# Moving the W1 low-part split and the folded MLP bias between engines and to later points in the schedule

A Trainium2 kernel in raw Bass, reviewed for correctness before it was run.

## The reference

~~~python
import numpy as np
import jax
import jax.numpy as jnp
def _softmax(x, axis=-1):
    return jax.nn.softmax(x, axis=axis)
def _gelu(x):
    return jax.nn.gelu(x, approximate=True)
def _silu(x):
    return jax.nn.silu(x)
def _sigmoid(x):
    return jax.nn.sigmoid(x)
def _layernorm(x, axis=-1, eps=1e-05):
    m = jnp.mean(x, axis=axis, keepdims=True)
    v = jnp.var(x, axis=axis, keepdims=True)
    return (x - m) / jnp.sqrt(v + eps)
def _scatter_add(tgt, idx, src, axis=0):
    return tgt.at[idx].add(src)
def _segment_sum(src, seg, n):
    return jax.ops.segment_sum(src, seg, n)
kernel_name = 'mk_xattn_ffn_d1_seqx_r8_70d7e3'
def setup_inputs(seed: int=0):
    np.random.seed(seed)
    _w = jnp.asarray
    def _rec_inputs():
        import jax
        import jax.numpy as jnp
        _rk = jax.random.key(seed)
        x = -0.0003929 + 0.9999 * jax.random.normal(jax.random.fold_in(_rk, 1), (128, 64, 128), jnp.float32)
        _lenS = 64 - jax.random.randint(jax.random.fold_in(_rk, 7), (128,), 0, max(1, 64 // 4) + 1, jnp.int32)
        _lenS2 = 64 - jax.random.randint(jax.random.fold_in(_rk, 8), (128,), 0, max(1, 64 // 4) + 1, jnp.int32)
        _ctx_1024P = jax.random.normal(jax.random.fold_in(_rk, 11), (128, 16, 128), jnp.float32)
        _ctx_1024c = jax.random.dirichlet(jax.random.fold_in(_rk, 511), 0.3 * jnp.ones((16,), jnp.float32), (128, 64))
        _ctx_1024t = jnp.einsum('bsk,bkd->bsd', _ctx_1024c, _ctx_1024P)
        _ctx_1024t = _ctx_1024t * jax.lax.rsqrt(jnp.mean(jnp.square(_ctx_1024t)) + 1e-12) * 0.953939
        ctx_1024 = 2.81802e-05 + 1.00001 * (_ctx_1024t + 0.3 * jax.random.normal(jax.random.fold_in(_rk, 611), (128, 64, 128), jnp.float32))
        return (x, ctx_1024)
    x, ctx_1024 = _rec_inputs()
    def _L0_xattn_setup():
        import jax, jax.numpy as jnp
        import numpy as np
        EPS = 1e-08
        LN_EPS = 1e-05
        def _layernorm(x, g, b):
            mu = jnp.mean(x, axis=-1, keepdims=True)
            var = jnp.var(x, axis=-1, keepdims=True)
            return (x - mu) * jax.lax.rsqrt(var + LN_EPS) * g + b
        def _prob(x):
            x = jnp.tanh(x) * 0.499 + 0.5
            return jnp.clip(x / (jnp.sum(x, axis=-1, keepdims=True) + EPS), EPS)
        key = jax.random.key(seed)
        ks = jax.random.split(key, 8)
        B, N, D = (8, 256, 128)
        H = 4 * D
        s = 0.02
        return {'q': jax.random.normal(ks[0], (B, N, D), jnp.float32), 'k': jax.random.normal(ks[1], (B, N, D), jnp.float32), 'v': jax.random.normal(ks[2], (B, N, D), jnp.float32), 'W_diff': jax.random.normal(ks[3], (D, D), jnp.float32) * s, 'b_diff': jnp.zeros((D,), jnp.float32), 'ln_g': jnp.ones((D,), jnp.float32), 'ln_b': jnp.zeros((D,), jnp.float32), 'W1': jax.random.normal(ks[4], (H, D), jnp.float32) * s, 'b1': jnp.zeros((H,), jnp.float32), 'W2': jax.random.normal(ks[5], (D, H), jnp.float32) * s, 'b2': jnp.zeros((D,), jnp.float32)}
    _L0_xattn_all = _L0_xattn_setup()
    _L0_xattn_in = {k: v for k, v in _L0_xattn_all.items() if k in ('W_diff', 'b_diff', 'ln_g', 'ln_b', 'W1', 'b1', 'W2', 'b2')}
    del _L0_xattn_all
    def _L0_ffn_setup():
        import jax, jax.numpy as jnp
        import numpy as np
        FP8_MAX = 448.0
        SCALE = 1.0
        _FP8_DTYPE = getattr(jnp, 'float8_e4m3fn', jnp.float16)
        def quantize_e4m3(t, scale):
            return jnp.clip(t / scale, -FP8_MAX, FP8_MAX).astype(_FP8_DTYPE)
        key = jax.random.key(seed)
        kx, kw = jax.random.split(key)
        B, N, C, F = (8, 512, 128, 128)
        x = jax.random.normal(kx, (B, N, C), dtype=jnp.float32)
        weight = jax.random.normal(kw, (F, C), dtype=jnp.float32) * 0.02
        bias = jnp.zeros((F,), dtype=jnp.float32)
        return {'x': x, 'weight': weight, 'bias': bias}
    _L0_ffn_all = _L0_ffn_setup()
    _L0_ffn_in = {k: v for k, v in _L0_ffn_all.items() if k in ('weight', 'bias')}
    del _L0_ffn_all
    return {'x': x, 'ctx_1024': ctx_1024, 'L0_xattn_W_diff': _L0_xattn_in['W_diff'], 'L0_xattn_b_diff': _L0_xattn_in['b_diff'], 'L0_xattn_ln_g': _L0_xattn_in['ln_g'], 'L0_xattn_ln_b': _L0_xattn_in['ln_b'], 'L0_xattn_W1': _L0_xattn_in['W1'], 'L0_xattn_b1': _L0_xattn_in['b1'], 'L0_xattn_W2': _L0_xattn_in['W2'], 'L0_xattn_b2': _L0_xattn_in['b2'], 'L0_ffn_weight': _L0_ffn_in['weight'], 'L0_ffn_bias': _L0_ffn_in['bias']}
def reference(x, ctx_1024, L0_xattn_W_diff, L0_xattn_b_diff, L0_xattn_ln_g, L0_xattn_ln_b, L0_xattn_W1, L0_xattn_b1, L0_xattn_W2, L0_xattn_b2, L0_ffn_weight, L0_ffn_bias):
    import jax
    import jax.numpy as jnp
    def _L0_xattn_ref(q, k, v, W_diff, b_diff, ln_g, ln_b, W1, b1, W2, b2):
        import jax, jax.numpy as jnp
        import numpy as np
        EPS = 1e-08
        LN_EPS = 1e-05
        def _layernorm(x, g, b):
            mu = jnp.mean(x, axis=-1, keepdims=True)
            var = jnp.var(x, axis=-1, keepdims=True)
            return (x - mu) * jax.lax.rsqrt(var + LN_EPS) * g + b
        def _prob(x):
            x = jnp.tanh(x) * 0.499 + 0.5
            return jnp.clip(x / (jnp.sum(x, axis=-1, keepdims=True) + EPS), EPS)
        D = q.shape[-1]
        q_prob = _prob(q)
        k_prob = _prob(k)
        log_ratio = jnp.log(q_prob) - jnp.log(k_prob)
        sid = jnp.einsum('bnd,bmd->bnm', q_prob - k_prob, log_ratio)
        sid_sim = -sid
        attn = jax.nn.softmax(sid_sim / D ** 0.5, axis=-1)
        attn_feat = jnp.einsum('bnm,bmd->bnd', attn, v)
        f_diff = (v - attn_feat) @ W_diff.T + b_diff + q
        h = _layernorm(f_diff, ln_g, ln_b)
        mlp = jax.nn.gelu(h @ W1.T + b1, approximate=False) @ W2.T + b2
        out = mlp + f_diff
        return _layernorm(out, ln_g, ln_b)
    def _L0_ffn_ref(x, weight, bias):
        import jax, jax.numpy as jnp
        import numpy as np
        FP8_MAX = 448.0
        SCALE = 1.0
        _FP8_DTYPE = getattr(jnp, 'float8_e4m3fn', jnp.float16)
        def quantize_e4m3(t, scale):
            return jnp.clip(t / scale, -FP8_MAX, FP8_MAX).astype(_FP8_DTYPE)
        B, N, C = x.shape
        x2d = x.reshape(B * N, C)
        x_mat = quantize_e4m3(x2d, SCALE).astype(jnp.float16)
        w_mat = quantize_e4m3(weight, SCALE).astype(jnp.float16)
        out2d = (x_mat @ w_mat.T).astype(jnp.float32) * (SCALE * SCALE)
        out2d = out2d + bias
        return out2d.reshape(B, N, -1)
    x = x + _L0_xattn_ref(_layernorm(x, axis=-1), ctx_1024, ctx_1024, L0_xattn_W_diff, L0_xattn_b_diff, L0_xattn_ln_g, L0_xattn_ln_b, L0_xattn_W1, L0_xattn_b1, L0_xattn_W2, L0_xattn_b2)
    x = x + _L0_ffn_ref(_layernorm(x, axis=-1), L0_ffn_weight, L0_ffn_bias)
    return x
_drawn_inputs = setup_inputs
def setup_inputs(seed=0):
    import zlib
    import numpy as np
    out = dict(_drawn_inputs(seed))
    spreads = {'L0_xattn_b_diff': (0.0, 0.1),
     'L0_xattn_ln_g': (1.0, 0.2),
     'L0_xattn_ln_b': (0.0, 0.1),
     'L0_xattn_b1': (0.0, 0.735),
     'L0_xattn_b2': (0.0, 0.1),
     'L0_ffn_bias': (0.0, 0.1)}
    factors = {}
    for name, (base, spread) in spreads.items():
        noise = np.random.default_rng([zlib.crc32(name.encode()), seed]).standard_normal(out[name].shape)
        drawn = base * np.exp(spread * noise) if base else spread * noise
        out[name] = jnp.asarray(drawn.astype(out[name].dtype))
    for name, factor in factors.items():
        out[name] = (out[name] * factor).astype(out[name].dtype)
    return out
~~~

## The kernel before

This version passed the check below.

Parts that the change does not touch are left out, as marked.

~~~python
from contextlib import ExitStack
import concourse.bass as bass
from concourse import mybir
F32 = mybir.dt.float32
F32R = mybir.dt.float32r
BF16 = mybir.dt.bfloat16
F16 = mybir.dt.float16
F8 = mybir.dt.float8e4
ALU = mybir.AluOpType
ACT = mybir.ActivationFunctionType
AX = mybir.AxisListType
P = 128
LN_EPS = 1e-5
PROB_EPS = 1e-8
TANH_GAIN, TANH_SHIFT = 0.499, 0.5
E4M3FN_MAX = 448.0
E4M3_SAFE = 128.0
class Chunk:
    def __init__(self, half, odd, lag, chunks):
        self.n = 2 * half + (odd - lag)
        self.pair = half + (odd - lag) // 2
        self.buf = (odd - lag) % 2
        self.live = not isinstance(half, int) or 0 <= self.n < chunks
def wait(eng, sem, count):
    if isinstance(count, int) and count <= 0:
        return
    eng.wait_ge(sem, count)
def is_chunk(k, n):
    return isinstance(k.n, int) and k.n == n
def run_steps(eng, chunks, last_lag, step):
# ... lines 31 to 38 left out
def xattn_ffn_kernel(nc, x, ctx_in, W_diff, b_diff, ln_g, ln_b, W1, b1, W2, b2, Wf, bf, out):
    B, S, D = x.shape
    HID = W1.shape[0]
    HB = HID // P
    assert D == P and 2 * S == P
    T = B * S // P
    G = 4
    C = G * D
    NC = T // G
    EPW = 256
# ... lines 49 to 51 left out
    with ExitStack() as ctx:
        def sb(name, shape, dt=F32):
            return ctx.enter_context(nc.sbuf_tensor(name, shape, dt))
        def sem(name):
            return ctx.enter_context(nc.semaphore(name))
        bank = [ctx.enter_context(nc.psum_tensor(f"bank{i}", [P, 512], F32)) for i in range(8)]
        X = sb("X", [P, T * D])
        TQK = sb("TQK", [P, 2 * T * D])
        TQ = TQK[:, 0:T * D]
        TK = TQK[:, T * D:2 * T * D]
        F = sb("F", [P, T * D])
        PV = sb("PV", [P, T * (D + 1)])
        SUM = sb("SUM", [P, 2 * T])
        SUMQ, SUMK = SUM[:, 0:T], SUM[:, T:2 * T]
        NORM = sb("NORM", [P, 2 * T])
        RNORM = sb("RNORM", [P, 2 * T])
        GAINQ = sb("GAINQ", [P, T])
        GAINK = sb("GAINK", [P, T])
        HALFK = sb("HALFK", [P, T])
        SHIFT = sb("SHIFT", [P, T])
        NRATIO = sb("NRATIO", [P, T])
        LRATIO = sb("LRATIO", [P, T])
        VARF = sb("VARF", [P, T])
        RSTDF = sb("RSTDF", [P, T])
# ... lines 76 to 79 left out
        WdT = sb("WdT", [P, D])
        W1h = sb("W1h", [P, HID], F32R)
        W1l = sb("W1l", [P, HID], F32R)
        b1c = sb("b1c", [P, HB])
        b1_raw = sb("b1_raw", [P, HB])
        W2T = sb("W2T", [P, HB * D])
        Wf_raw = sb("Wf_raw", [P, D])
        Wf8 = sb("Wf8", [P, D], F8)
# ... lines 88 to 91 left out
        row_mean = sb("row_mean", [P, 1])
        g_col = sb("g_col", [P, 1])
        b_col = sb("b_col", [P, 1])
        LN_c = sb("LN_c", [P, 4 * C])
        ctx_c = LN_c[:, 0:2 * C]
        q_c = sb("q_c", [P, 2 * C])
        vT_c = sb("vT_c", [P, 2 * C])
        diff_c, dT_c = q_c, vT_c
        lT_c = sb("lT_c", [P, 2 * C])
        E_c = sb("E_c", [P, 2 * C])
        hTh = sb("hTh", [P, 2 * C], F32R)
        hTl = sb("hTl", [P, 2 * C], F32R)
        xstat = sb("xstat", [P, 2 * G * 6])
        xmv = sb("xmv", [P, 2 * G * 2])
        xgap = sb("xgap", [P, 2 * G])
        xvar = sb("xvar", [P, 2 * G])
        xrstd = sb("xrstd", [P, 2 * G])
        nrden = sb("nrden", [P, 2 * G])
        sso = sb("sso", [P, 2 * G])
        ovar = sb("ovar", [P, 2 * G])
        orstd = sb("orstd", [P, 2 * G])
        hid_c = TQ[:, 0:2 * HB * C]
        h_c = q_c
        x1_c = vT_c
        xq_c = ctx_c[:, 0:C // 2].bitcast(F8)
        xqT_c = ctx_c[:, C:2 * C].bitcast(BF16)
        r16_c = LN_c[:, 2 * C:3 * C].bitcast(F16)
        Wd_raw = E_c[:, 0:D]
        W1_raw, W1u = LN_c[:, 2 * C:2 * C + HB * D], LN_c[:, 3 * C:3 * C + HID]
        W2_raw, W1g = lT_c[:, 0:HID], lT_c[:, C:C + HID]
        wq = [SUM[:, :], NORM[:, :], RNORM[:, :]]
        centre = E_c[:, D:2 * D]
        VT_B, P_B = (bank[0], bank[7]), (bank[1], bank[2])
        D_B, L_B, S_B, EP_B = bank[2], bank[3], (bank[4], bank[7]), ((bank[5], bank[6]), (bank[0], bank[1]))
        M1_B, M2_B, HT_B, XQ_B, FF_B = (bank[0], bank[1]), (bank[2], bank[3]), bank[4], bank[5], bank[6]
        def chunk(t, k, width=C):
            return t[:, bass.ds(k.n * width, width)] if not isinstance(k.n, int) else t[:, k.n * width:(k.n + 1) * width]
        def buf(t, k, width=C):
            return t[:, k.buf * width:(k.buf + 1) * width]
        def tile(t, k, i):
            return t[:, k.buf * C + i * D:k.buf * C + (i + 1) * D]
        def tanh_both(k):
            sides = TQK[:, :].rearrange("p (s c) -> p s c", s=2)
            at = k.n * C
            return sides[:, :, bass.ds(at, C)] if not isinstance(at, int) else sides[:, :, at:at + C]
        def ln_tile(side, k, i):
            at = (2 * k.buf + side) * C + i * D
            return LN_c[:, at:at + D]
        def tiles(ap):
            return ap.rearrange("p (t d) -> p t d", d=D)
        def per_tile(t, k, i=0, n=G):
# ... lines 143 to 156 left out
        wd_in, bd_in, bd_ready, rows_in, w_in, wf_in, consts = sem("wd_in"), sem("bd_in"), sem("bd_ready"), sem("rows_in"), sem("w_in"), sem("wf_in"), sem("consts")
        rows_ready, wd_ps, wd_sb, w_ps, w_sb = (
            sem("rows_ready"), sem("wd_ps"), sem("wd_sb"), sem("w_ps"), sem("w_sb"))
        b1_ps, w_done, wf_step, wf_q, wf_ps, wf_sb, fb_ready, e_zero = (
            sem("b1_ps"), sem("w_done"), sem("wf_step"), sem("wf_q"), sem("wf_ps"), sem("wf_sb"),
            sem("fb_ready"), sem("e_zero"))
        x_in = [sem(f"x_in{i}") for i in range(2)]
# ... lines 164 to 187 left out
        q_norms, shift_ready, nratio_ready, b1_ready = (
            sem("q_norms"), sem("shift_ready"), sem("nratio_ready"), sem("b1_ready"))
        CONSTS = 8
        K_NORM_STEPS = 3
        EARLY = NC - 2
        block = ctx.enter_context(nc.Block())
        @block.sync
        def _(sp):
# ... lines 196 to 203 left out
            sp.dma_start(W1_raw.rearrange("p (j d) -> p j d", d=D),
                         W1.rearrange("(j p) d -> p j d", p=P)).then_inc(w_in, 16)
            sp.dma_start(W2_raw, W2).then_inc(w_in, 16)
            sp.dma_start(g_col[:, :], ln_g.unsqueeze(1), allow_slow_non_contiguous=True).then_inc(w_in, 16)
            sp.dma_start(b_col[:, :], ln_b.unsqueeze(1), allow_slow_non_contiguous=True).then_inc(w_in, 16)
            sp.dma_start(b1_raw[:, :], b1.rearrange("(j p) -> p j", p=P),
                         allow_slow_non_contiguous=True).then_inc(w_in, 16)
            for n in range(2, 4):
                load(Chunk(n // 2, n % 2, 0, NC))
# ... lines 213 to 226 left out
        def _(pool):
# ... lines 228 to 231 left out
            pool.memset(pow_c[:, :], -0.5).then_inc(consts, 1)
            pool.wait_ge(consts, 3)
            pool.tensor_scalar(centre, ident[:, :], -1.0 / D, None, ALU.add).then_inc(consts, 1)
            pool.memset(eps_c[:, :], LN_EPS).then_inc(consts, 1)
            pool.tensor_copy(ident8[:, :], ident[:, :], saturate=False).then_inc(consts, 1)
            pool.memset(half_c[:, :], TANH_SHIFT).then_inc(consts, 1)
            pool.memset(PV[:, :].rearrange("p (t w) -> p t w", w=D + 1)[:, :, D:D + 1], -1.0).then_inc(consts, 1)
            def phase1(at):
                k = at(0)
                if k.live:
                    pool.wait_ge(x_var, k.n + 1)
                    wait(pool, q_ready, k.n - 1)
                    pool.tensor_tensor(buf(xrstd, k, G), buf(xvar, k, G), pow_c[:, :], ALU.pow).then_inc(x_rstd, 1)
                k = at(1)
                if k.live:
                    pool.wait_ge(q_ready, k.n + 1)
                    pool.tensor_tensor(tiles(chunk(F, k)), tiles(buf(q_c, k)), over_tiles(bd_r),
                                       ALU.add).then_inc(qb_ready, 1)
                if is_chunk(k, 2):
                    pool.wait_ge(w_ps, 1)
                    pool.memset(E_c[:, :], 0.0).then_inc(e_zero, 1)
                    pool.wait_ge(w_sb, 1)
                    pool.tensor_tensor(W1l[:, :], W1g, W1h[:, :].bitcast(F32), ALU.subtract).then_inc(w_done, 1)
            pool.wait_ge(bd_ready, 1)
            run_steps(pool, NC, 1, phase1)
            def phase2(at):
                k = at(0)
                if k.live:
                    wait(pool, dT_ps, k.n - 1)
                    if is_chunk(k, 1):
                        pool.wait_ge(tanh_q, NC)
                    pool.tensor_tensor(tiles(buf(diff_c, k)), tiles(chunk(TK, k)),
                                       over_features(per_tile(GAINK, k)), ALU.mult).then_inc(kscaled, 1)
                    pool.wait_ge(kscaled, k.n + 1)
                    if is_chunk(k, 0):
                        pool.wait_ge(shift_ready, 1)
                    pool.tensor_tensor(tiles(buf(diff_c, k)), tiles(buf(diff_c, k)),
                                       over_features(per_tile(SHIFT, k)), ALU.add).then_inc(kpart, 1)
                    pool.tensor_tensor(tiles(chunk(X, k)), tiles(chunk(X, k)), over_tiles(b_r),
                                       ALU.add).then_inc(xb_ready, 1)
            pool.wait_ge(k_norms, K_NORM_STEPS)
            pool.wait_ge(tanh_q, NC - 1)
            run_steps(pool, NC, 0, phase2)
            n = [0]
# ... lines 276 to 283 left out
            link(pool.tensor_copy(wq[1], Wf8[:, :]))
            link(pool.tensor_scalar(wq[2], wq[0], 0.5, None, ALU.mult))
            link(pool.tensor_copy(Wf8[:, :], wq[2], saturate=False))
            link(pool.tensor_copy(wq[2], Wf8[:, :]))
            link(pool.tensor_scalar(wq[2], wq[2], 2.0, None, ALU.mult))
            link(pool.tensor_tensor(wq[0], wq[0], wq[0], ALU.mult))
            link(pool.tensor_scalar(wq[0], wq[0], E4M3_SAFE * E4M3_SAFE, None, ALU.is_gt))
            link(pool.tensor_tensor(wq[2], wq[2], wq[1], ALU.subtract))
            link(pool.tensor_tensor(wq[2], wq[2], wq[0], ALU.mult))
            pool.tensor_tensor(wq[1], wq[1], wq[2], ALU.add).then_inc(wf_q, 1)
            def phase3(at):
                k = at(2)
                if k.live:
                    pool.wait_ge(ovar_ready, k.n + 1)
                    wait(pool, xn_ready, k.n - 1)
                    pool.tensor_tensor(buf(ovar, k, G), buf(sso, k, G), eps_c[:, :], ALU.add).then_inc(oeps_ready, 1)
                    pool.wait_ge(oeps_ready, k.n + 1)
                    pool.tensor_tensor(buf(orstd, k, G), buf(ovar, k, G), pow_c[:, :], ALU.pow).then_inc(orstd_ready, 1)
                k = at(6)
                if k.live:
                    pool.wait_ge(r16_ready, k.n + 1)
                    pool.wait_ge(x1b_ready, k.n + 1)
                    pool.tensor_tensor(chunk(F, k), buf(r16_c, k), chunk(F, k), ALU.add).then_inc(y_ready, 1)
                k = at(4)
                if k.live:
                    pool.wait_ge(x1_ready, k.n + 1)
                    pool.tensor_tensor(tiles(chunk(F, k)), tiles(buf(x1_c, k)), over_tiles(bf_r),
                                       ALU.add).then_inc(x1b_ready, 1)
                k = at(0)
                if k.live:
                    pool.wait_ge(h_ready, k.n + 1)
                    pool.tensor_tensor(tiles(chunk(F, k)), tiles(chunk(F, k)), over_tiles(b2_r),
                                       ALU.add).then_inc(fb_ready, 1)
                k = at(3)
                if k.live:
# ... lines 319 to 324 left out
        def _(act):
            act.dma_start(Wd_raw, W_diff).then_inc(wd_in, 16)
            act.dma_start(bd_r, b_diff.unsqueeze(0).broadcast_to([P, D])).then_inc(bd_in, 16)
            act.wait_ge(wd_ps, 1)
            act.activation(WdT[:, :], bank[6][:, 0:D], ACT.Copy).then_inc(wd_sb, 1)
            def phase1(at):
                k = at(0)
# ... lines 332 to 336 left out
                    last.then_inc(tanh_k, 1)
                    act.wait_ge(vT_ps, k.n + 1)
                    wait(act, P_ps, k.n - 1)
                    act.activation(buf(vT_c, k), VT_B[k.buf][:, :], ACT.Copy).then_inc(vT_sb, 1)
                k = at(1)
                if k.live:
                    act.wait_ge(P_ps, k.n + 1)
                    if is_chunk(k, 0):
                        act.wait_ge(consts, CONSTS)
                    act.activation(pv_chunk(k), tiles(P_B[k.buf][:, :]), ACT.Copy).then_inc(P_sb, 1)
                k = at(2)
                if k.live:
                    act.wait_ge(q_ready, k.n + 1)
                    for i in range(G):
                        last = act.activation(all_tile(TQ, k, i), tile(q_c, k, i), ACT.Tanh,
                                              accum_out=per_tile(SUMQ, k, i, 1))
                    last.then_inc(tanh_q, 1)
                if is_chunk(k, 0):
                    act.wait_ge(w_ps, 1)
                    act.wait_ge(w_in, 16 * 5)
                    act.activation(W1u, bank[3][:, :], ACT.Copy)
                    act.activation(W1g, bank[3][:, :], ACT.Identity, scale=g_col[:, 0:1])
                    act.activation(W1h[:, :], bank[3][:, :], ACT.Identity, scale=g_col[:, 0:1])
                    act.activation(W2T[:, :], bank[4][:, :], ACT.Copy).then_inc(w_sb, 1)
            run_steps(act, NC, 2, phase1)
            act.preload_act_table_set("natural_log_exp_and_others")
            def f_rstd(start, end):
                cols = slice(start * G, end * G)
                act.wait_ge(fvar_ready, end)
                act.activation(VARF[:, cols], VARF[:, cols], ACT.Ln, bias=eps_c[:, 0:1]).then_inc(fln_ready, 1)
                act.wait_ge(fln_ready, 1 if start == 0 else 2)
                act.activation(RSTDF[:, cols], VARF[:, cols], ACT.Exp, scale=-0.5).then_inc(frstd, 1)
            def phase2(at):
                k = at(0)
                if k.live:
                    wait(act, lr_ready, k.n - 1)
                    wait(act, lT_ps, k.n - 1)
                    act.activation(LN_c[:, k.buf * 2 * C:(k.buf + 1) * 2 * C].rearrange("p (s c) -> p s c", s=2),
                                   tanh_both(k), ACT.Ln, bias=half_c[:, 0:1], scale=TANH_GAIN).then_inc(ln_ready, 1)
                if is_chunk(k, 0):
                    act.wait_ge(nratio_ready, 1)
                    act.activation(LRATIO[:, :], NRATIO[:, :], ACT.Ln).then_inc(lratio, 1)
                k = at(2)
                if k.live:
                    act.wait_ge(s_ps, k.n + 1)
                    wait(act, ep_ps, k.n - 1)
                    for h in range(2):
                        rows_h = slice(h * S, (h + 1) * S)
                        last = act.activation(tiles(buf(E_c, k))[rows_h, :, rows_h],
                                              tiles(S_B[k.buf][:, :])[rows_h, :, rows_h],
                                              ACT.Exp, scale=-float(D) ** -0.5)
                    last.then_inc(e_ready, 1)
                k = at(1)
                if k.live:
# ... lines 391 to 393 left out
                    act.wait_ge(lT_ps, k.n + 1)
                    act.activation(buf(lT_c, k), L_B[:, :], ACT.Copy).then_inc(lT_sb, 1)
                k = at(3)
                if k.live:
                    act.wait_ge(f_ready, k.n + 1)
                    for i in range(G):
                        last = act.activation(all_tile(TK, k, i), all_tile(F, k, i), ACT.Square,
                                              scale=float(D) ** -0.5, accum_out=per_tile(VARF, k, i, 1))
                    last.then_inc(fvar_ready, 1)
                if is_chunk(k, EARLY - 1):
                    f_rstd(0, EARLY)
            act.wait_ge(w_done, 1)
            act.wait_ge(b1_ready, 1)
            act.wait_ge(e_zero, 1)
            run_steps(act, NC, 3, phase2)
            f_rstd(EARLY, NC)
            act.preload_act_table_set("gelu_and_others")
            act.wait_ge(wf_ps, 1)
            act.activation(WfT[:, :], bank[7][:, 0:D], ACT.Copy).then_inc(wf_sb, 1)
            def phase3(at):
                h, m, o, q = at(0), at(1), at(2), at(5)
                def gelu(j):
                    if m.live:
                        act.wait_ge(m1_ps, HB * m.n + (j + 1))
                        if j == 0:
                            wait(act, m2_ps, m.n - 1)
                        act.activation(buf(hid_c, m, HB * C)[:, j * C:(j + 1) * C], M1_B[j % 2][:, :], ACT.Gelu,
                                       bias=b1c[:, j:j + 1]).then_inc(gelu_ready, 1)
                gelu(0)
                gelu(1)
                if h.live:
                    act.wait_ge(hT_ps, h.n + 1)
                    wait(act, m1_ps, HB * (h.n - 1))
                    act.activation(buf(hTh, h), HT_B[:, :], ACT.Copy).then_inc(hi_ready, 1)
                if o.live:
                    act.wait_ge(o_ready, o.n + 1)
                    wait(act, oeps_ready, o.n - 1)
                    for i in range(G):
                        last = act.activation(all_tile(TK, o, i), all_tile(F, o, i), ACT.Square,
                                              scale=float(D) ** -0.5,
                                              accum_out=sso[:, o.buf * G + i:o.buf * G + i + 1])
                    last.then_inc(ovar_ready, 1)
# ... lines 436 to 446 left out
        def _(dve):
            def centre_row(row, steps_before):
                n = steps_before
                dve.tensor_reduce(row_mean[:, :], row, AX.X, ALU.add).then_inc(row_step, 1)
                dve.wait_ge(row_step, n + 1)
                dve.tensor_scalar(row_mean[:, :], row_mean[:, :], 1.0 / D, None, ALU.mult).then_inc(row_step, 1)
                dve.wait_ge(row_step, n + 2)
                return dve.tensor_scalar(row, row, row_mean[:, :], None, ALU.subtract)
            dve.wait_ge(bd_in, 16)
            centre_row(bd_r, 0).then_inc(bd_ready, 1)
            def stats_terms(k, taken, halves):
# ... lines 458 to 460 left out
                dve.wait_ge(taken, k.n + 1)
                dve.tensor_tensor(mv, st[:, :, 1:3], st[:, :, 4:6], ALU.add)
                dve.tensor_tensor(gap, st[:, :, 1], st[:, :, 4], ALU.subtract).then_inc(halves, 1)
            def stats_halves(k, halves, terms):
                mv = xmv[:, k.buf * G * 2:(k.buf + 1) * G * 2].rearrange("p (t s) -> p t s", s=2)
                gap = buf(xgap, k, G)
                dve.wait_ge(halves, k.n + 1)
                dve.scalar_tensor_tensor(out=gap, in0=gap, scalar=0.25, in1=gap, op0=ALU.mult, op1=ALU.mult)
                dve.tensor_scalar(mv[:, :, 1], mv[:, :, 1], 1.0 / D, LN_EPS, ALU.mult, ALU.add)
                dve.tensor_scalar(mv[:, :, 0], mv[:, :, 0], 0.5, None, ALU.mult).then_inc(terms, 1)
            def stats_var(k, terms, done):
                mv = xmv[:, k.buf * G * 2:(k.buf + 1) * G * 2].rearrange("p (t s) -> p t s", s=2)
                dve.wait_ge(terms, k.n + 1)
                dve.tensor_tensor(buf(xvar, k, G), buf(xgap, k, G), mv[:, :, 1], ALU.add).then_inc(done, 1)
            def k_side_norms():
                dve.wait_ge(tanh_k, NC)
                dve.tensor_scalar(NORM[:, T:2 * T], SUMK, TANH_GAIN, TANH_SHIFT * D + PROB_EPS,
                                  ALU.mult, ALU.add).then_inc(k_norms, 1)
                dve.wait_ge(k_norms, 1)
                dve.reciprocal(RNORM[:, T:2 * T], NORM[:, T:2 * T]).then_inc(k_norms, 1)
                dve.wait_ge(k_norms, 2)
                dve.tensor_scalar(GAINK[:, :], RNORM[:, T:2 * T], -TANH_GAIN, None, ALU.mult)
                dve.tensor_scalar(HALFK[:, :], RNORM[:, T:2 * T], TANH_SHIFT, None, ALU.mult).then_inc(k_norms, 1)
            def phase1(at):
                s, q, r = at(0), at(1), at(3)
                if s.live:
                    dve.wait_ge(x_in[s.buf], 16 * (s.pair + 1))
                    for i in range(G):
                        last = dve.bn_stats(xstat[:, (s.buf * G + i) * 6:(s.buf * G + i + 1) * 6], all_tile(X, s, i))
                    last.then_inc(x_bn, 1)
                if r.live:
                    dve.wait_ge(qb_ready, r.n + 1)
                    dve.wait_ge(P_sb, r.n + 1)
                    dve.tensor_tensor(tiles(chunk(F, r)), tiles(chunk(F, r)), pv_chunk(r), ALU.add).then_inc(pq_ready, 1)
                if is_chunk(r, 0):
                    dve.wait_ge(b1_ps, 1)
                    dve.tensor_tensor(b1c[:, :], bank[5][:, 0:HB], b1_raw[:, :], ALU.add).then_inc(b1_ready, 1)
                if is_chunk(r, NC - 2):
                    k_side_norms()
                if s.live:
                    wait(dve, q_ready, s.n - 1)
                    stats_terms(s, x_bn, x_halves)
                    stats_halves(s, x_halves, x_terms)
                    stats_var(s, x_terms, x_var)
                if q.live:
                    dve.wait_ge(x_rstd, q.n + 1)
                    wait(dve, tanh_q, q.n - 1)
                    wait(dve, qb_ready, q.n - 1)
                    for i in range(G):
                        m = (q.buf * G + i) * 2
                        last = dve.tensor_scalar(tile(q_c, q, i), all_tile(X, q, i), xmv[:, m:m + 1],
                                                 xrstd[:, q.buf * G + i:q.buf * G + i + 1], ALU.subtract, ALU.mult)
                    last.then_inc(q_ready, 1)
            run_steps(dve, NC, 3, phase1)
            dve.wait_ge(tanh_q, NC)
            dve.tensor_scalar(NORM[:, 0:T], SUMQ, TANH_GAIN, TANH_SHIFT * D + PROB_EPS,
                              ALU.mult, ALU.add).then_inc(q_norms, 1)
            dve.wait_ge(q_norms, 1)
            dve.reciprocal(RNORM[:, 0:T], NORM[:, 0:T]).then_inc(q_norms, 1)
            dve.wait_ge(q_norms, 2)
            dve.wait_ge(k_norms, K_NORM_STEPS)
            dve.scalar_tensor_tensor(out=SHIFT[:, :], in0=RNORM[:, 0:T], scalar=TANH_SHIFT, in1=HALFK[:, :],
                                     op0=ALU.mult, op1=ALU.subtract).then_inc(shift_ready, 1)
            dve.tensor_tensor(NRATIO[:, :], NORM[:, T:2 * T], RNORM[:, 0:T], ALU.mult).then_inc(nratio_ready, 1)
            dve.tensor_scalar(GAINQ[:, :], RNORM[:, 0:T], TANH_GAIN, None, ALU.mult).then_inc(q_norms, 1)
            dve.wait_ge(q_norms, 3)
            def phase2(at):
                k = at(0)
                if k.live:
                    dve.wait_ge(kpart, k.n + 1)
                    for i in range(G):
                        last = dve.scalar_tensor_tensor(out=tile(diff_c, k, i), in0=all_tile(TQ, k, i),
                                                        scalar=per_tile(GAINQ, k, i, 1),
                                                        in1=tile(diff_c, k, i), op0=ALU.mult, op1=ALU.add)
                    last.then_inc(diff_ready, 1)
                    dve.wait_ge(ln_ready, k.n + 1)
                    for i in range(G):
                        last = dve.scalar_tensor_tensor(out=ln_tile(1, k, i), in0=ln_tile(0, k, i),
                                                        scalar=per_tile(LRATIO, k, i, 1), in1=ln_tile(1, k, i),
                                                        op0=ALU.add, op1=ALU.subtract)
                    last.then_inc(lr_ready, 1)
                k = at(2)
                if k.live:
                    dve.wait_ge(ep_ps, k.n + 1)
                    for hb in range(2):
                        o = k.buf * G + 2 * hb
                        last = dve.reciprocal(nrden[:, o:o + 2],
                                              EP_B[k.buf][hb][:, :].rearrange("p (t w) -> p t w", w=EPW)[:, :, D])
                    last.then_inc(rden, 1)
                    dve.wait_ge(rden, k.n + 1)
                    for i in range(G):
                        ep = EP_B[k.buf][i // 2][:, (i % 2) * EPW:(i % 2) * EPW + D]
                        last = dve.scalar_tensor_tensor(out=all_tile(F, k, i), in0=ep,
                                                        scalar=nrden[:, k.buf * G + i:k.buf * G + i + 1],
                                                        in1=all_tile(F, k, i), op0=ALU.mult, op1=ALU.add)
                    last.then_inc(f_ready, 1)
            dve.wait_ge(lratio, 1)
# ... lines 558 to 561 left out
            def phase3(at):
                h, o, x1, q = at(0), at(2), at(3), at(4)
                if h.live:
                    wait(dve, hT_ps, h.n - 1)
                    if is_chunk(h, EARLY):
                        dve.wait_ge(frstd, 2)
                    dve.tensor_tensor(tiles(buf(h_c, h)), tiles(chunk(F, h)), over_features(per_tile(RSTDF, h)),
                                      ALU.mult).then_inc(h_ready, 1)
                if o.live:
                    dve.wait_ge(m2_ps, o.n + 1)
                    dve.wait_ge(fb_ready, o.n + 1)
                    dve.tensor_tensor(chunk(F, o), M2_B[o.buf][:, :], chunk(F, o), ALU.add).then_inc(o_ready, 1)
                if x1.live:
                    dve.wait_ge(orstd_ready, x1.n + 1)
                    for i in range(G):
                        last = dve.scalar_tensor_tensor(out=all_tile(F, x1, i), in0=all_tile(F, x1, i),
                                                        scalar=orstd[:, x1.buf * G + i:x1.buf * G + i + 1],
                                                        in1=g_r, op0=ALU.mult, op1=ALU.mult)
                    last.then_inc(xn_ready, 1)
                    dve.wait_ge(xn_ready, x1.n + 1)
                    wait(dve, x1b_ready, x1.n - 1)
                    wait(dve, xq_ready, x1.n - 1)
                    dve.tensor_tensor(buf(x1_c, x1), chunk(X, x1), chunk(F, x1), ALU.add).then_inc(x1_ready, 1)
                if q.live:
                    wait(dve, xqT_ps, q.n - 1)
# ... lines 587 to 593 left out
                if q.live:
                    for i in range(G):
                        m = (q.buf * G + i) * 2
                        last = dve.tensor_scalar(tile(xq_c, q, i), tile(x1_c, q, i), xmv[:, m:m + 1],
                                                 xrstd[:, q.buf * G + i:q.buf * G + i + 1],
                                                 ALU.subtract, ALU.mult, saturate=False)
                    last.then_inc(xq_ready, 1)
                if x1.live:
                    wait(dve, x1_rstd, x1.n - 1)
                    stats_terms(x1, x1_bn, x1_halves)
                if h.live:
                    dve.wait_ge(hi_ready, h.n + 1)
                    dve.tensor_tensor(buf(hTl, h), HT_B[:, :], buf(hTh, h).bitcast(F32),
                                      ALU.subtract).then_inc(lo_ready, 1)
                if x1.live:
                    stats_halves(x1, x1_halves, x1_terms)
                    stats_var(x1, x1_terms, x1_var)
            dve.wait_ge(xb_ready, NC)
            dve.wait_ge(frstd, 1)
            run_steps(dve, NC, 4, phase3)
        @block.tensor
        def _(pe):
            pe.wait_ge(consts, CONSTS)
            pe.wait_ge(wd_in, 16)
            pe.matmul(bank[6][:, 0:D], Wd_raw, centre, start=True, stop=True).then_inc(wd_ps, 1)
            def phase1(at):
                k = at(1)
                if is_chunk(k, 1):
                    pe.wait_ge(w_in, 16 * 5)
                    for j in range(HB):
                        pe.transpose(bank[3][:, j * D:(j + 1) * D], W1_raw[:, j * D:(j + 1) * D], ident[:, :])
                        last = pe.matmul(bank[4][:, j * D:(j + 1) * D], W2_raw[:, j * D:(j + 1) * D], centre,
                                         start=True, stop=True)
                    last.then_inc(w_ps, 1)
                if is_chunk(k, 2):
                    pe.wait_ge(w_sb, 1)
                    for j in range(HB):
                        last = pe.matmul(bank[5][:, j:j + 1], W1u[:, j * D:(j + 1) * D], b_col[:, :],
                                         start=True, stop=True)
                    last.then_inc(b1_ps, 1)
                if k.live:
                    if is_chunk(k, 0):
                        pe.wait_ge(wd_sb, 1)
                    pe.wait_ge(vT_sb, k.n + 1)
                    wait(pe, P_sb, k.n - 1)
                    for i in range(G):
                        last = pe.matmul(P_B[k.buf][:, i * D:(i + 1) * D], tile(vT_c, k, i), WdT[:, :],
                                         start=True, stop=True)
                    last.then_inc(P_ps, 1)
                k = at(0)
                if k.live:
                    pe.wait_ge(ctx_sem[k.buf], 16 * (k.pair + 1))
                    wait(pe, vT_sb, k.n - 1)
                    for i in range(G):
                        last = pe.transpose(VT_B[k.buf][:, i * D:(i + 1) * D], tile(ctx_c, k, i), ident[:, :])
                    last.then_inc(vT_ps, 1)
            run_steps(pe, NC, 1, phase1)
            def phase2(at):
                k = at(2)
                if k.live:
                    pe.wait_ge(e_ready, k.n + 1)
                    wait(pe, f_ready, k.n - 1)
                    for i in range(G):
                        o = (i % 2) * EPW
                        last = pe.matmul(EP_B[k.buf][i // 2][:, o:o + D + 1], tile(E_c, k, i),
                                         all_tile(PV, k, i, D + 1, D + 1), start=True, stop=True)
                    last.then_inc(ep_ps, 1)
                k = at(1)
                if k.live:
                    pe.wait_ge(dT_sb, k.n + 1)
                    pe.wait_ge(lT_sb, k.n + 1)
                    wait(pe, e_ready, k.n - 1)
                    for i in range(G):
                        last = pe.matmul(S_B[k.buf][:, i * D:(i + 1) * D], tile(lT_c, k, i), tile(dT_c, k, i),
                                         start=True, stop=True)
                    last.then_inc(s_ps, 1)
                k = at(0)
                if k.live:
                    pe.wait_ge(diff_ready, k.n + 1)
# ... lines 673 to 681 left out
            pe.wait_ge(P_sb, NC)
            pe.wait_ge(w_done, 1)
            run_steps(pe, NC, 2, phase2)
            pe.wait_ge(wf_q, 1)
            pe.wait_ge(e_ready, NC)
            pe.transpose(bank[7][:, 0:D], wq[1], ident[:, :]).then_inc(wf_ps, 1)
            def phase3(at):
                h, m, q = at(0), at(1), at(5)
                def mlp1(j):
                    if m.live:
                        if j == 0:
                            pe.wait_ge(hi_ready, m.n + 1)
                            pe.wait_ge(lo_ready, m.n + 1)
                        wait(pe, gelu_ready, HB * m.n + (j - 1))
                        ps = M1_B[j % 2][:, :]
                        w_hi, w_lo = W1h[:, j * P:(j + 1) * P], W1l[:, j * P:(j + 1) * P]
                        pe.matmul(ps, w_hi, buf(hTh, m), start=True, stop=False)
                        pe.matmul(ps, w_hi, buf(hTl, m), start=False, stop=False)
                        pe.matmul(ps, w_lo, buf(hTh, m), start=False, stop=True).then_inc(m1_ps, 1)
                def mlp2(j):
                    if m.live:
                        if j == 0:
                            wait(pe, o_ready, m.n - 1)
                        pe.wait_ge(gelu_ready, HB * m.n + (j + 1))
                        for i in range(G):
                            last = pe.matmul(M2_B[m.buf][:, i * D:(i + 1) * D],
                                             buf(hid_c, m, HB * C)[:, j * C + i * D:j * C + (i + 1) * D],
                                             W2T[:, j * D:(j + 1) * D], start=(j == 0 and i == 0), stop=(j == HB - 1),
                                             skip_group_check=True)
                        if j == HB - 1:
                            last.then_inc(m2_ps, 1)
                mlp1(0)
# ... lines 714 to 747 left out
_INS = ['x', 'ctx_1024', 'L0_xattn_W_diff', 'L0_xattn_b_diff', 'L0_xattn_ln_g', 'L0_xattn_ln_b', 'L0_xattn_W1',
        'L0_xattn_b1', 'L0_xattn_W2', 'L0_xattn_b2', 'L0_ffn_weight', 'L0_ffn_bias']
def kernel(**inputs):
# ... lines 751 to 756 left out
    for name in _INS:
        a = _np.ascontiguousarray(inputs[name])
        arrays[f"in_{name}_dram"] = a
        args.append(nc.dram_tensor(f"in_{name}_dram", a.shape, _mybir.dt.from_np(a.dtype), kind="ExternalInput").ap())
    shape = arrays["in_x_dram"].shape
    args.append(nc.dram_tensor("out_0_dram", shape, _mybir.dt.float32, kind="ExternalOutput").ap())
# ... lines 763 to 766 left out
~~~

## The change

The kernel holds gain-scaled W1 as a high and a low float32r part. The change drops the scaled copy `W1g` that ScalarE staged in SBUF for GpSimd. VectorE instead forms `W1l` in one instruction straight from the transposed weights in PSUM, as `bank[3] * g_col - W1h`, near the end of phase 1. The bias fold (`b1_ps` matmuls and the `b1c` add) moves from early in phase 1 to its end, and the key-side norms move one step earlier, so early steps carry less setup work.

~~~diff
--- before.py
+++ after.py
@@ -117,9 +117,9 @@
         xqT_c = ctx_c[:, C:2 * C].bitcast(BF16)
         r16_c = LN_c[:, 2 * C:3 * C].bitcast(F16)
         Wd_raw = E_c[:, 0:D]
         W1_raw, W1u = LN_c[:, 2 * C:2 * C + HB * D], LN_c[:, 3 * C:3 * C + HID]
-        W2_raw, W1g = lT_c[:, 0:HID], lT_c[:, C:C + HID]
+        W2_raw = lT_c[:, 0:HID]
         wq = [SUM[:, :], NORM[:, :], RNORM[:, :]]
         centre = E_c[:, D:2 * D]
         VT_B, P_B = (bank[0], bank[7]), (bank[1], bank[2])
         D_B, L_B, S_B, EP_B = bank[2], bank[3], (bank[4], bank[7]), ((bank[5], bank[6]), (bank[0], bank[1]))
@@ -249,10 +249,8 @@
                                        ALU.add).then_inc(qb_ready, 1)
                 if is_chunk(k, 2):
                     pool.wait_ge(w_ps, 1)
                     pool.memset(E_c[:, :], 0.0).then_inc(e_zero, 1)
-                    pool.wait_ge(w_sb, 1)
-                    pool.tensor_tensor(W1l[:, :], W1g, W1h[:, :].bitcast(F32), ALU.subtract).then_inc(w_done, 1)
             pool.wait_ge(bd_ready, 1)
             run_steps(pool, NC, 1, phase1)
             def phase2(at):
                 k = at(0)
@@ -354,9 +352,8 @@
                 if is_chunk(k, 0):
                     act.wait_ge(w_ps, 1)
                     act.wait_ge(w_in, 16 * 5)
                     act.activation(W1u, bank[3][:, :], ACT.Copy)
-                    act.activation(W1g, bank[3][:, :], ACT.Identity, scale=g_col[:, 0:1])
                     act.activation(W1h[:, :], bank[3][:, :], ACT.Identity, scale=g_col[:, 0:1])
                     act.activation(W2T[:, :], bank[4][:, :], ACT.Copy).then_inc(w_sb, 1)
             run_steps(act, NC, 2, phase1)
             act.preload_act_table_set("natural_log_exp_and_others")
@@ -491,13 +488,14 @@
                 if r.live:
                     dve.wait_ge(qb_ready, r.n + 1)
                     dve.wait_ge(P_sb, r.n + 1)
                     dve.tensor_tensor(tiles(chunk(F, r)), tiles(chunk(F, r)), pv_chunk(r), ALU.add).then_inc(pq_ready, 1)
-                if is_chunk(r, 0):
-                    dve.wait_ge(b1_ps, 1)
-                    dve.tensor_tensor(b1c[:, :], bank[5][:, 0:HB], b1_raw[:, :], ALU.add).then_inc(b1_ready, 1)
-                if is_chunk(r, NC - 2):
+                if is_chunk(r, NC - 3):
                     k_side_norms()
+                    dve.wait_ge(w_sb, 1)
+                    dve.scalar_tensor_tensor(out=W1l[:, :], in0=bank[3][:, :], scalar=g_col[:, 0:1],
+                                             in1=W1h[:, :].bitcast(F32), op0=ALU.mult,
+                                             op1=ALU.subtract).then_inc(w_done, 1)
                 if s.live:
                     wait(dve, q_ready, s.n - 1)
                     stats_terms(s, x_bn, x_halves)
                     stats_halves(s, x_halves, x_terms)
@@ -523,8 +521,10 @@
                                      op0=ALU.mult, op1=ALU.subtract).then_inc(shift_ready, 1)
             dve.tensor_tensor(NRATIO[:, :], NORM[:, T:2 * T], RNORM[:, 0:T], ALU.mult).then_inc(nratio_ready, 1)
             dve.tensor_scalar(GAINQ[:, :], RNORM[:, 0:T], TANH_GAIN, None, ALU.mult).then_inc(q_norms, 1)
             dve.wait_ge(q_norms, 3)
+            dve.wait_ge(b1_ps, 1)
+            dve.tensor_tensor(b1c[:, :], bank[5][:, 0:HB], b1_raw[:, :], ALU.add).then_inc(b1_ready, 1)
             def phase2(at):
                 k = at(0)
                 if k.live:
                     dve.wait_ge(kpart, k.n + 1)
@@ -624,14 +624,8 @@
                         pe.transpose(bank[3][:, j * D:(j + 1) * D], W1_raw[:, j * D:(j + 1) * D], ident[:, :])
                         last = pe.matmul(bank[4][:, j * D:(j + 1) * D], W2_raw[:, j * D:(j + 1) * D], centre,
                                          start=True, stop=True)
                     last.then_inc(w_ps, 1)
-                if is_chunk(k, 2):
-                    pe.wait_ge(w_sb, 1)
-                    for j in range(HB):
-                        last = pe.matmul(bank[5][:, j:j + 1], W1u[:, j * D:(j + 1) * D], b_col[:, :],
-                                         start=True, stop=True)
-                    last.then_inc(b1_ps, 1)
                 if k.live:
                     if is_chunk(k, 0):
                         pe.wait_ge(wd_sb, 1)
                     pe.wait_ge(vT_sb, k.n + 1)
@@ -647,8 +641,12 @@
                     for i in range(G):
                         last = pe.transpose(VT_B[k.buf][:, i * D:(i + 1) * D], tile(ctx_c, k, i), ident[:, :])
                     last.then_inc(vT_ps, 1)
             run_steps(pe, NC, 1, phase1)
+            pe.wait_ge(w_sb, 1)
+            for j in range(HB):
+                last = pe.matmul(bank[5][:, j:j + 1], W1u[:, j * D:(j + 1) * D], b_col[:, :], start=True, stop=True)
+            last.then_inc(b1_ps, 1)
             def phase2(at):
                 k = at(2)
                 if k.live:
                     pe.wait_ge(e_ready, k.n + 1)
~~~

## The check

The check is the build for the chip, then a run in the instruction-level simulator with its race detector on. The run must end, and the outputs must be finite and agree with the reference within bounds. The ways it can end:

A. it passes
B. a data race: two accesses to the same memory (SBUF, PSUM or DRAM) that nothing orders, a PSUM bank conflict among them
C. a semaphore race: a wait that different increments can meet, or an increment or clear that is not ordered with a wait and can change what the wait sees
D. deadlock or hang: instructions wait on each other for ever, whether the build finds the cycle, the simulator stops, or the run times out
E. NaN or inf turns up in an output or on the way
F. wrong values: finite, but they differ from the reference by more than the check allows
G. a read of memory that was never written or still holds another tile's data, or an access out of bounds
H. the build refuses the kernel: no space, an operand or instruction that the hardware rules do not allow, or a check of the builder such as low-precision accumulation
I. the chip stops the program with an error

## The review, before the run

Sizes: T = 64 tiles, G = 4, NC = 16, C = 512, HB = 4.

**Does the new branch run?** `is_chunk` is true only when the chunk number is a Python int. `is_chunk(r, NC - 3)` has lag 3, so it falls on step 16. Lag 0 is already dead there (n = 16), so the step cannot sit in a runtime loop whose chunks all count as live. ScalarE's existing `is_chunk(k, EARLY - 1)` (13 at lag 3) is the same step. `w_done` therefore rises exactly once.

**bank[3].** PE writes it at its step 2 (`w_ps`). ScalarE reads it for `W1u` and `W1h`, then raises `w_sb` on the later `W2T` copy. VectorE reads it after `dve.wait_ge(w_sb, 1)`, so the two readers do not overlap. No phase 1 work uses bank 3: `VT_B` is banks 0 and 7, `P_B` is banks 1 and 2. The next writer is `L_B` in PE phase 2, behind `pe.wait_ge(w_done, 1)`. The longer lifetime is covered.

**W1u in LN_c[3C:4C].** It must now survive until PE finishes phase 1. `ctx_c` covers only 0:2C. The first overwrite is ScalarE's phase 2 Ln for buffer 1. ScalarE enters phase 2 only after `act.wait_ge(b1_ready, 1)`, which follows VectorE's wait on `b1_ps`. Safe.

**bank[5].** PE writes four columns after phase 1 and VectorE reads them after `b1_ps`. PE next writes the bank through `EP_B[0]`, after `e_ready` from ScalarE, which comes after `b1_ready`. Safe.

**g_col, b_col, b1_raw.** Five DMAs make `w_in` 80. PE and ScalarE both wait for 80 before `w_ps` and `w_sb`; VectorE inherits that through `w_sb` and `b1_ps`.

**lT_c and E_c.** Dropping `W1g` only frees the second half of `lT_c`. The `E_c` memset still waits for `w_ps`, after the last use of `centre`.

**Deadlock.**
- At step 16 VectorE waits for `tanh_k` 16, the first part of ScalarE step 15. ScalarE step 14 before it needs `q_ready` 13 and `P_ps` 14. VectorE has already raised `q_ready` to 15. PE's `P_ps` 14 needs `vT_sb` 14 and `P_sb` 12, neither of which depends on VectorE step 16.
- PE's tail needs `w_sb` from step 2, then `P_sb` 16 and `w_done`; neither waits for phase 2.
- VectorE issues `NRATIO` and `b1c` before it waits for `lratio`. ScalarE needs `b1_ready` to enter phase 2 and produce `lratio`. The order is right; the reverse would hang.

**Earlier key norms.** `k_norms` can now reach 3 before `q_ready` reaches 16. GpSimd still waits for `q_ready` 16 in its own last phase 1 step before phase 2 changes X or `q_c`. `SUMK` is complete at `tanh_k` 16.

**Removed waits.** GpSimd no longer waits for `w_sb`, but it no longer reads anything that wait protected. PE's step 3 wait moved together with its matmuls.

**Semaphores.** `w_sb`, `w_done`, `b1_ps` and `b1_ready` each have one increment and waits for 1.

**Legality.** The new instruction has one PSUM tensor input, one SBUF tensor and one SBUF pointer scalar, all starting at partition 0. The Trainium skill's PSUM page allows VectorE one PSUM tensor input and bars GpSimd from PSUM, which fits the move. The phase 2 `F` update has the same operand mix, and `hTl` is already a VectorE float32r output with a PSUM input.

**Numerics.** The fp32 product minus the rounded high part is the residual computed before. The bias terms are unchanged.

**Least trust:** the lifetime of bank 3 and `W1u`, stretched across all of phase 1, together with waits in the omitted sync-engine lines. A wait there on `w_done` or `b1_ready` before a chunk load would now hang; the visible code gives no reason for one.

A 91%, B 3%, C 1%, D 2%, E 0.5%, F 1%, G 0.5%, H 1%, I 0%

Forecast: A

## The result

The version failed with a data race.

~~~text
RaceCondition: Single-core race (core 0)
WRITE(q_c) without proper synchronization with prior op READ(q_c) which is Pool instruction #45, but this WRITE is only synchronized with Pool instructions through #44.
Prior Instruction I-218 :  PL TensorTensor out=[dt.float32@F_set:R[Pool_tmp_223][[8192, 128], [1, 512]]] in=[dt.float32@q_c_set:[[1024, 128], [1, 512]], dt.float32@rows_set:[[640, 128], [0, 4], [1, 128]]] op=AluOpType.add  update:S[qb_ready]++1
Current Instruction I-231 :  PL TensorTensor wait:S[tanh_q]>=15 out=[dt.float32@q_c_set:[[1024, 128], [1, 512]]] in=[dt.float32@TQK_set+8192:[[16384, 128], [1, 512]], dt.float32@GAINK_set:[[64, 128], [1, 4], [0, 128]]] op=AluOpType.mult  update:S[kscaled]++1
~~~

## The repair

A later version passed the same check. Against the failing version:

~~~diff
--- before.py
+++ after.py
@@ -262,18 +262,19 @@
                                        over_features(per_tile(GAINK, k)), ALU.mult).then_inc(kscaled, 1)
                     pool.wait_ge(kscaled, k.n + 1)
                     if is_chunk(k, 0):
                         pool.wait_ge(shift_ready, 1)
                     pool.tensor_tensor(tiles(buf(diff_c, k)), tiles(buf(diff_c, k)),
                                        over_features(per_tile(SHIFT, k)), ALU.add).then_inc(kpart, 1)
                     pool.tensor_tensor(tiles(chunk(X, k)), tiles(chunk(X, k)), over_tiles(b_r),
                                        ALU.add).then_inc(xb_ready, 1)
             pool.wait_ge(k_norms, K_NORM_STEPS)
+            pool.wait_ge(qb_ready, NC)
             pool.wait_ge(tanh_q, NC - 1)
             run_steps(pool, NC, 0, phase2)
             n = [0]
             def link(ins):
                 n[0] += 1
                 ins.then_inc(wf_step, 1)
                 pool.wait_ge(wf_step, n[0])
             pool.wait_ge(wf_in, 16)
             link(pool.tensor_scalar(wq[0], Wf_raw[:, :], E4M3FN_MAX, -E4M3FN_MAX, ALU.min, ALU.max))
~~~

## Why

The race is between two GpSimd instructions on the first half of `q_c`.

- **The read.** It is the phase 1 add that fills `F` from `q_c` plus `bd_r` and raises `qb_ready`. The message gives `q_c_set` without an offset, so this is buffer 0 and an even chunk. The last even chunk is 14.
- **The write.** It is the first instruction of GpSimd's phase 2, which raises `kscaled`. Its input `TQK_set+8192` is the start of `TK` (64 * 128 = 8192), so k.n = 0. Because `diff_c` is `q_c`, it overwrites buffer 0.

The changed line is `if is_chunk(r, NC - 3):`, formerly `if is_chunk(r, NC - 2):`. On VectorE it follows `dve.wait_ge(qb_ready, r.n + 1)`.

Before the change r.n was 14, so VectorE had seen `qb_ready` at 15, meaning chunk 14's add was complete, before it raised `k_norms`. GpSimd's `pool.wait_ge(k_norms, K_NORM_STEPS)` therefore also told GpSimd that its own chunk 14 add was done. That second duty of `k_norms` is stated nowhere in the printed code.

After the change r.n is 13, so `k_norms` implies only `qb_ready` 14, which is chunk 13's add. The other routes do not fill the gap:

- `tanh_q` 15 rests on `q_ready` 15. VectorE raises that at its step 15, having seen at most `qb_ready` 13.
- GpSimd's wait for `q_ready` 16 rests on VectorE step 16. There both `dve.wait_ge(qb_ready, r.n + 1)` and `wait(dve, qb_ready, q.n - 1)` ask for 14.
- `shift_ready` does follow `qb_ready` 16. However, GpSimd waits for it after the `kscaled` multiply, which is too late for this write.

The numbers in the message agree. At step 15 GpSimd issues the `pow` of chunk 15 and then the add of chunk 14. `q_ready` 16 follows `x_rstd` 16, so that `pow` is known to be complete: "through #44". The add is the next instruction, #45, and nothing covers it.

Buffer 1 is not exposed on GpSimd. Its last read there is chunk 15's add and its first overwrite is phase 2 chunk 1. The `shift_ready` wait at chunk 0 lies between them.

The repair is one line, `pool.wait_ge(qb_ready, NC)`, placed before phase 2; everything else in that hunk is context. It makes GpSimd wait for the completion of all sixteen of its own adds before any write to `diff_c`. It is a real ordering and so a cure in the checker's terms. It cannot hang, since all sixteen increments come earlier in GpSimd's own code.

By the argument above, `NC - 1` would have covered the reported read (not run). So would moving the norms back to `NC - 2` (not run).

The repaired version keeps the bank 3 subtraction on VectorE, the moved bias fold and the early norms, and it passes. The bank 3 subtraction and the moved bias fold did not cause the failure; the early norms did, by dropping the ordering that the added wait restores. The body of `run_steps` is not printed, so the step numbers assume that lag 0 at step t is chunk t. The absolute instruction number 45 cannot be counted from the printed lines.

## On a chip

Probably only the checker objects: the Trainium skill's "GPSIMD Engine Reference" says each Q7 core serves its own 16 partitions and starts the next Pool instruction once its share of the last is finished. Both instructions here work elementwise on the same 128 partitions, so the overwrite would follow the read on the same core. This is inferred from that page and the operands; no chip run is shown.

## The review in hindsight

The review went to the right place and closed it on the wrong evidence: "GpSimd still waits for `q_ready` 16 in its own last phase 1 step before phase 2 changes X or `q_c`." `q_ready` says that VectorE has finished writing `q_c`. It does not say that GpSimd has finished reading it. The review did not ask which semaphore proves GpSimd's own read complete before GpSimd's own write.

The visible code showed the gap. The reader of `q_c` on GpSimd raises `qb_ready`, and the printed GpSimd code does not wait on `qb_ready`. The path that had covered chunk 14 ran through VectorE's `dve.wait_ge(qb_ready, r.n + 1)` just above `k_side_norms()`. Putting in r.n = 14 and then r.n = 13 gives 15 and 14, while buffer 0's last read needs 15.

The review did notice that `k_norms` now comes earlier. It checked `q_ready` and `SUMK`, and not which earlier waits `k_norms` had been carrying. It named the lifetimes of bank 3 and `W1u` as least trusted; those held, as the repaired run shows.

## What to carry to other kernels

When a semaphore increment moves earlier in an engine's code, list every wait that stood above it before and no longer does. Its waiters may have relied on those waits for buffers the semaphore's name does not mention. For each buffer reused across a phase boundary, find the semaphore raised by the last read on each engine that reads it and work out with numbers what count the next writer has seen, even when reader and writer are on the same engine. A wait on the producer's semaphore does not by itself show that a consumer has finished.
